# A change to a kernel

A Trainium2 kernel in raw Bass. Each change is traced through the code before it is run; then its result is given, and at the end why.

## The inputs

The reference program's inputs, by name, type and shape:

~~~text
x: float32 [3125, 64]
src: int32 [100000]
dst: int32 [100000]
edge_attr_64: float32 [100000, 64]
edge_type_8: int32 [100000]
edge_weight: float32 [100000]
L0_gnn_W0: float32 [64, 64]
L0_gnn_b0: float32 [64]
L0_gnn_a0: float32 [1, 128]
L0_gnn_ab0: float32 [1]
L0_gnn_W1: float32 [64, 64]
L0_gnn_b1: float32 [64]
L0_gnn_a1: float32 [1, 128]
L0_gnn_ab1: float32 [1]
L0_gnn_W2: float32 [64, 64]
L0_gnn_b2: float32 [64]
L0_gnn_a2: float32 [1, 128]
L0_gnn_ab2: float32 [1]
L1_gnn_u: float32 [16, 64]
L1_gnn_W1a: float32 [128, 128]
L1_gnn_b1a: float32 [128]
L1_gnn_W1b: float32 [128, 64]
L1_gnn_b1b: float32 [64]
L1_gnn_W2a: float32 [192, 128]
L1_gnn_b2a: float32 [128]
L1_gnn_W2b: float32 [128, 64]
L1_gnn_b2b: float32 [64]
L2_gnn_weight: float32 [8, 64, 64]
L2_gnn_self_loop_w: float32 [64, 64]
L3_gnn_W1p: float32 [128, 64]
L3_gnn_b1p: float32 [128]
L3_gnn_W1n: float32 [128, 64]
L3_gnn_b1n: float32 [128]
L3_gnn_W2p: float32 [64, 128]
L3_gnn_b2p: float32 [64]
L3_gnn_W2n: float32 [64, 128]
L3_gnn_b2n: float32 [64]
~~~

## The kernel

This version passes the check below. Parts that the changes do not touch are left out, as marked.

~~~python
import concourse.bass as bass
from concourse import mybir
from contextlib import ExitStack, contextmanager
FP32 = mybir.dt.float32
FP16 = mybir.dt.float16
BF16 = mybir.dt.bfloat16
UINT8 = mybir.dt.uint8
INT32 = mybir.dt.int32
INT16 = mybir.dt.int16
ALU = mybir.AluOpType
ACT = mybir.ActivationFunctionType
AX = mybir.AxisListType
P = 128
N = 3125
# ... lines 15 to 18 left out
TN = 125
NT = N // TN
NPAD = NT * P
ET = 784
# ... lines 23 to 25 left out
BATCH = 4
PRE_JOBS = 8
ET_LOADED = NT * PRE_JOBS * BATCH
# ... lines 29 to 32 left out
NTRIPLE = BINS // SLOTS
NCHUNK = NTRIPLE * NT
NTILE = NCHUNK * SLOTS
LEFT = NTILE * P
FIRST_FETCH = 5
NSLOT = LEFT + EPAD + 2 * P
FIELD = H + 3
REC = H + 7
# ... lines 41 to 46 stand in the diff
MOVED_SEARCH = (10, 8, 8)
SHIFT_BLOCKS, BLOCK_GROUPS = 5, 5
MOVED_DENSE = (range(24), range(23), range(23))
WIN = 25
NWIN = N // WIN
GROUP_WIN = 5
GROUP = GROUP_WIN * WIN
NGROUP = N // GROUP
# ... lines 55 to 100 left out
def semaphores(nc, tag):
    held = []
    def sem(name):
        held.append(nc.alloc_semaphore(f"{tag}_{name}"))
        return held[-1]
    yield sem
    nc.clear_and_free_semaphores(held)
    nc.all_engine_barrier()
class Chain:
    def __init__(self, eng, sem):
        self.eng, self.sem, self.n = eng, sem, 0
# ... lines 112 to 132 left out
class Program:
    def __init__(self, nc, ctx, dram):
        self.nc, self.ctx, self.dram = nc, ctx, dram
        sb = self.sb
        self.x = sb("x", [P, NT, D])
        self.h = sb("h", [P, NT, D])
        self.acc = sb("acc", [P, NT, FIELD])
        self.ident = sb("ident", [P, P])
        self.ident16 = sb("ident16", [P, P], FP16)
        self.lane = sb("lane", [P, RELS])
        self.minus_lane = sb("minus_lane", [P, 1])
        self.bin_lane = sb("bin_lane", [P, BIN_ROWS])
        self.bin_first = sb("bin_first", [P, BINS])
        self.all_rows = sb("all_rows", [P, NT, P], INT16)
        self.tile_first = sb("tile_first", [P, NT, SLOTS])
        self.left_tiles = sb("left_tiles", [1, 1], INT32)
        self.idx = sb("idx", [P, ET_LOADED], INT32)
        self.zero_idx = sb("zero_idx", [P, 2], INT32)
        self.zero_rec = sb("zero_rec", [P, REC])
        self.dinv = sb("dinv", [P, NT, 2])
        self.d_low = sb("d_low", [P, NT])
        self.per_node = sb("per_node", [P, 4, NT])
        self.var = sb("var", [P, NT, 2])
        self.std = sb("std", [P, NT, 2])
        self.ones = sb("ones", [P, P])
        self.z = sb("z", [P, NT, ZROW])
        self.table = sb("table", [P, NT, H])
        self.node_midT = sb("node_midT", [P, NB * P])
        self.node_out = sb("node_out", [P, NB, D])
        self.big = sb("big", [P, NT, H])
        self.weight = {}
        for name, rows, cols in WEIGHTS:
            self.weight[name] = sb("w_" + name, [rows, cols])
        self.psum = ctx.enter_context(nc.psum_tensor("psum", [P, 8, 512], FP32))
        dram_rows = lambda name, rows, cols: nc.dram_tensor(name, (rows, cols), FP32, kind="Internal").ap()
        self.slots = dram_rows("slots", NSLOT, REC)
        self.recs = nc.dram_tensor("recs", (P, NT * STAGED * BATCH, REC), FP32, kind="Internal").ap()
        self.edge_rows = dram_rows("edge_rows", NPAD, H)
        self.x_rows = dram_rows("x_rows", NPAD, D)
        self.piece_rows = nc.dram_tensor("piece_rows", (NPAD, 3 * D), BF16, kind="Internal").ap()
        self.near_rows = dram_rows("near_rows", NPAD, D + 2)
        self.far_rows = dram_rows("far_rows", NPAD, H)
        self.term_rows = dram_rows("term_rows", NPAD, H)
        self.hot_rows = nc.dram_tensor("hot_rows", (NCHUNK, P, SLOTS * P), BF16, kind="Internal").ap()
    def place_slots(self):
        sb = self.sb
        self.slot_lo = sb("slot_lo", [P, NTILE], FP16)
        self.slot_key = sb("slot_key", [P, NTILE])
        self.slot_row = sb("slot_row", [P, NCHUNK], INT32)
        self.slot_dst = sb("slot_dst", [P, NTILE])
        self.slot_w = sb("slot_w", [P, NTILE, 2])
    def sb(self, name, shape, dtype=FP32):
        return self.ctx.enter_context(self.nc.sbuf_tensor(name, shape, dtype))
# ... lines 186 to 192 left out
def score_weights(k, chain, out, product, layer):
    v = k.nc.vector
    chain.link(v.memset(out[:, :], 0.0))
    v.tensor_copy(out[0:D, 0:D], k.weight[f"W0{layer}"][:, :])
    v.memset(out[D:D + 1, D:D + 1], 1.0)
    chain.link(v.tensor_copy(out[D:D + 1, 0:D], k.weight[f"b_0{layer}"][D:D + 1, :]))
    for j, name in enumerate(("a_src", "a_dst")):
        chain.link(v.tensor_tensor(product[:, :], out[:, 0:D], k.weight[f"{name}{layer}"][0:D + 1, :], ALU.mult))
        chain.link(v.tensor_reduce(out[:, D + 1 + j:D + 2 + j], product[:, :], AX.X, ALU.add))
def edge_slots(k, att, meta, keys):
    nc, d = k.nc, k.dram
    with ExitStack() as ctx, semaphores(nc, "es") as sem:
        sb = lambda name, shape, dt=FP32: ctx.enter_context(nc.sbuf_tensor("es_" + name, shape, dt))
# ... lines 206 to 208 left out
        marked, squared = sem("marked"), sem("squared")
# ... lines 210 to 232 left out
        mask, count = sb("mask", [P, 2, ET]), sb("count", [P, 2, ET])
# ... lines 234 to 237 left out
        total, before = sb("total", [P, 1]), sb("before", [P, 2])
# ... lines 239 to 247 left out
        with nc.Block() as block:
            @block.sync
            def _(sp):
# ... lines 251 to 263 left out
                for c in range(0, NCHUNK, FILL):
                    to = k.slots[c * SLOTS * P:(c + FILL) * SLOTS * P, :]
                    sp.dma_start(to.rearrange("(p s) f -> p (s f)", p=P), flat[:, 0:per]).then_inc(k.filled, 16)
            @block.scalar
            def _(act):
                act.wait_ge(ends_ready, 1)
                act.dma_start(att.ends[0, :].rearrange("(p t) -> p t", t=7), low[:, :]).then_inc(ends_out, 16)
                act.dma_start(att.ends[1, :].rearrange("(p t) -> p t", t=7), high[:, :]).then_inc(ends_out, 16)
                act.wait_ge(ends_out, 32)
                act.dma_start(all_low[:, :], att.ends[0, :].partition_broadcast(P)).then_inc(ends_in, 16)
                act.dma_start(all_high[:, :], att.ends[1, :].partition_broadcast(P)).then_inc(ends_in, 16)
                act.wait_ge(loaded, 4 * 16)
                nc.scalar.activation(meta[:, 0:ET, 1], w[:, :], ACT.Relu).then_inc(marked, 1)
                nc.scalar.activation(meta[:, 0:ET, 2], w[:, :], ACT.Relu, scale=-1.0).then_inc(marked, 1)
# ... lines 278 to 302 left out
            def _(pool):
# ... lines 304 to 318 left out
                nc.gpsimd.memset(meta[:, ET:, :], 0.0)
# ... lines 320 to 324 left out
                for j in range(2):
                    nc.gpsimd.dma_start(att.ranges[j, :].rearrange("(p o) -> p o", o=1), ends[0:NWIN, 2 + j:3 + j])\
                        .then_inc(ranges_out, 16)
                pool.wait_ge(ranges_out, 32)
                nc.gpsimd.dma_start(ranges[:, 0:2, :], att.ranges.rearrange("(o a) b -> o a b", o=1)).then_inc(ranges_in, 16)
            @block.vector
            def _(dve):
                v, chain = nc.vector, Chain(dve, step)
                v.memset(k.big[:, :, :], 0.0).then_inc(cleared, 1)
# ... lines 334 to 352 left out
                v.tensor_copy(keys.ramp[:, :], ramp_i[:, :])
                v.tensor_copy(keys.base[:, :], base_i[:, :])
                chain.link(v.tensor_copy(first_t[:, 0:1], first_t_i[:, :]))
                v.tensor_scalar(first_t[:, 1:2], first_t[:, 0:1], WIN - 1.0, None, ALU.add)
                v.memset(keys.s[:, ET:], -1.0)
                v.memset(keys.t[:, ET:], -1.0)
# ... lines 359 to 363 left out
                v.scalar_tensor_tensor(keys.t[:, 0:ET], high_part[:, :], -float(TN), plain_src[:, :], ALU.mult, ALU.add)
                chain.link(v.scalar_tensor_tensor(keys.s[:, 0:ET], high_part[:, :], float(WIN), plain_dst[:, :],
                                                  ALU.mult, ALU.add))
                magic_round(v, chain, window[:, :], plain_dst[:, :], 1.0 / WIN, -0.48)
                chain.link(v.scalar_tensor_tensor(keys.s[:, 0:ET], window[:, :], float(COLS - WIN), keys.s[:, 0:ET],
# ... lines 369 to 377 left out
                v.scalar_tensor_tensor(meta[:, 0:ET, 3], s_tile[:, :], pad, src[:, :], ALU.mult, ALU.add)
                chain.link(v.scalar_tensor_tensor(meta[:, 0:ET, 4], d_tile[:, :], pad, dst[:, :], ALU.mult, ALU.add))
                chain.link(v.tensor_scalar(meta[:, 0:ET, 4], meta[:, 0:ET, 4], 1.0, None, ALU.add))
                chain.link(v.tensor_copy(meta[:, 0:ET, 5], type_i[:, :]))
                chain.link(v.scalar_tensor_tensor(meta[:, 0:ET, 6], d_bin[:, :], -float(SPAN), dst[:, :], ALU.mult, ALU.add))
                chain.link(v.scalar_tensor_tensor(meta[:, 0:ET, 6], meta[:, 0:ET, 5], float(SPAN), meta[:, 0:ET, 6],
                                                  ALU.mult, ALU.add))
                v.memset(meta[:, 0:ET, 0], 1.0)
# ... lines 386 to 421 left out
                unused = (mask[:, 0, :], mask[:, 1, :], count[:, 0, :], count[:, 1, :])
# ... lines 423 to 435 left out
                for i in range(NT + 1):
                    if i >= 1:
                        dve.wait_ge(counted, i)
                        v.copy_predicated(rank[:, :], mask[:, (i - 1) % 2, :].bitcast(INT32),
                                          count[:, (i - 1) % 2, :]).then_inc(chosen, 1)
                    if i < NT:
                        dve.wait_ge(masked, i + 1)
                        v.tensor_tensor_scan(count[:, i % 2, :], same[:, :], mask[:, i % 2, :], carry[:, i:i + 1],
# ... lines 444 to 470 left out
                chain.link(v.tensor_copy(keys.win_bounds[:, :], ranges[:, 2, :]))
# ... lines 472 to 478 left out
            def _(pe):
# ... lines 480 to 487 left out
                for n, tiles in enumerate(batches):
                    for j, t in enumerate(tiles):
# ... lines 490 to 494 left out
                    for j, t in enumerate(tiles):
# ... lines 496 to 503 left out
class StagedRows:
    def __init__(self, k, sem):
        self.k = k
        flat = k.h[:, :, :].rearrange("p t c -> p (t c)")
        size = BATCH * REC
        places = (flat[:, 0:size], flat[:, size:2 * size], k.node_midT[:, 0:size])
        self.rows = [a.rearrange("p (t c) -> p t c", c=REC) for a in places]
        self.moved_in = [sem(f"moved_in{y}") for y in range(RING)]
        self.scattered = [sem(f"scattered{y}") for y in range(RING)]
        self.loads = self.moves = 0
    def load(self, sp):
        i, y = self.loads, self.loads % RING
        if i >= RING:
            sp.wait_ge(self.scattered[y], i // RING * (16 * BATCH))
        sp.dma_start(self.rows[y], self.k.recs[:, i * BATCH:(i + 1) * BATCH, :]).then_inc(self.moved_in[y], 16)
        self.loads += 1
    def scatter(self, pool):
        i, y, k = self.moves, self.moves % RING, self.k
        pool.wait_ge(self.moved_in[y], i // RING * 16 + 16)
        for t in range(BATCH):
            at = (i // STAGED * PRE_JOBS + DIRECT + i % STAGED) * BATCH + t
            pool.indirect_dma_start(k.slots, bass.IndirectOffsetOnAxis(k.idx[:, at:at + 1], 0),
                                    self.rows[y][:, t, :], None).then_inc(self.scattered[y], 16)
        self.moves += 1
    def finish(self, pool):
# ... lines 529 to 541 stand in the diff
        at = slice(y * MARK_LOADS, (y + 1) * MARK_LOADS)
        sp.dma_start(self.marks_now[:, at, :], by_group[:, at, :]).then_inc(self.marks_in[y], 16)
class Keys:
    def __init__(self, k, ctx, sem):
        self.k = k
        rows = lambda j, a: a[0:D, :, :].rearrange("p t c -> p (t c)")[:, j * BATCH * P:(j + 1) * BATCH * P]
        self.attr = [rows(j, k.table) if j < 6 else rows(j - 6, k.h) for j in range(PRE_JOBS)]
        self.attr_in = [sem(f"attr_in{j}") for j in range(PRE_JOBS)]
        sb = lambda name, shape, dt=FP32: ctx.enter_context(k.nc.sbuf_tensor("keys_" + name, shape, dt))
        self.s, self.t = sb("s", [P, ET + PAD_TILES]), sb("t", [P, ET + PAD_TILES])
        self.base = sb("base", [P, NWIN])
        self.ramp, self.win_bounds = sb("ramp", [P, COLS], FP16), sb("win_bounds", [1, NWIN], INT32)
    def load_attr(self, queue, g, j):
        first = (g * PRE_JOBS + j) * (BATCH * P)
        queue.dma_start(self.attr[j], self.k.dram["edge_attr_64"][:, first:first + BATCH * P]).then_inc(self.attr_in[j], 16)
def build_counts(k, att, meta, keys):
    nc = k.nc
    PS_SETS, SIDE_BANKS = 2, 4
    with ExitStack() as ctx:
        sb = lambda name, shape, dt=FP32: ctx.enter_context(nc.sbuf_tensor("bc_" + name, shape, dt))
        key_s, key_t, base_s, ramp, win_bounds = keys.s, keys.t, keys.base, keys.ramp, keys.win_bounds
        sem = ctx.enter_context(semaphores(nc, "bc"))
        lead_ready, lead_used = sem("lead_ready"), sem("lead_used")
        next_ready, next_used = sem("next_ready"), sem("next_used")
# ... lines 566 to 572 stand in the diff
        lead_t = [early[:, y * FIRST + LEAD * COLS:(y + 1) * FIRST].rearrange("p (u c) -> p u c", c=P) for y in range(2)]
        next_s, next_t = sb("next_s", [P, 2, NEXT, COLS], FP16), sb("next_t", [P, 2, NEXT, P], FP16)
# ... lines 575 to 581 stand in the diff
        direct_made, staged_made = sem("direct_made"), sem("staged_made")
        rec_out = [sem(f"rec_out{j}") for j in range(STAGED)]
        side_done, side_taken = sem("side_done"), sem("side_taken")
# ... lines 585 to 592 left out
        def count_cols(g):
            first = g % 2 * GROUP
            return counts[:, g // 2 % 2, :, first:first + GROUP]
        ALL_JOBS = NGROUP * SIDES + PRE_JOBS - SIDES + NMARK
# ... lines 597 to 605 left out
        def last_marks(i):
            job = NGROUP * SIDES + i + PRE_JOBS - SIDES
            return job, 2 * PS_SETS + job % SIDE_BANKS
        def window_range(eng, at):
            word = eng.value_load(win_bounds[0:1, at:at + 1], min_val=PACK * 0 + 1, max_val=PACK * ET + ET // MORE)
            bound = "edge_slots bounds it"
            first = nc.s_assert_within(word >> 9, 0, ET, skip_runtime_bounds_check_because=bound)
            return first, nc.s_assert_within(word & (PACK - 1), 1, ET // MORE, skip_runtime_bounds_check_because=bound)
        def block_count(eng):
            done = nc.alloc_registers("blocks", engines=(eng.engine,))
            nc.regs_mov(done, 1)
            return done, lambda: nc.snap(done, engines=(eng.engine,), min_val=1, max_val=1 + NWIN * ET // MORE)
        with nc.Block() as block:
            @block.vector
            def _(dve):
# ... lines 621 to 632 left out
                done, blocks = block_count(dve)
                for at in range(NWIN):
# ... lines 635 to 642 left out
                    before = blocks()
# ... lines 644 to 651 left out
            def _(pe):
                def products(y, tiles, from_s, from_t, start, used):
# ... lines 654 to 670 left out
                def turn_marks(g, i, job, bank, mark_sum=False):
# ... lines 672 to 674 left out
                    for t in range(a, b):
                        last = nc.tensor.matmul(k.psum[0:GROUP, bank, (t - a) * P:(t - a + 1) * P], above[:, t, :],
# ... lines 677 to 681 left out
                done, blocks = block_count(pe)
                for at in range(NWIN):
# ... lines 684 to 690 left out
                    products(y, LEAD, lead_s[z], lead_t[z], True, lead_used)
                    pe.wait_ge(next_ready, at + 1)
                    products(y, NEXT, next_s[:, z, :, :], next_t[:, z, :, :], False, next_used)
                    before = blocks()
                    with pe.Fori(0, steps) as i:
                        pe.wait_ge(more_ready, before + i)
                        pe.sem_inc(fence, 1)
                        products(y, MORE, more_s, more_t, False, more_used)
# ... lines 699 to 702 left out
                    for n, x in enumerate(sides(g, w)):
# ... lines 704 to 707 left out
                for i in range(NMARK):
                    turn_marks(NGROUP - 1, i, *last_marks(i))
            @block.scalar
            def _(act):
                def take_window(g, w):
                    act.wait_ge(summed, g * GROUP_WIN + w + 1)
                    if w == 0 and g % 2 == 0 and g >= 4:
                        act.wait_ge(counts_out[g // 2 % 2], g // 4 * 16)
# ... lines 716 to 720 left out
                def take_rec(g, j):
# ... lines 722 to 728 left out
                                         ACT.Copy).then_inc(side_taken, 1)
                    first = (g * PRE_JOBS + j) * BATCH
                    nc.scalar.activation(rec[:, j, :, H:REC], meta[:, first:first + BATCH, :], ACT.Copy)\
# ... lines 732 to 740 stand in the diff
                    act.wait_ge(evacuated, (g + 1) * GROUP_WIN)
                    nc.scalar.activation(above[:, :, :], count_cols(g), ACT.Sign).then_inc(above_ready, 1)
                nc.scalar.preload_act_table(ACT.Copy)
                for g in range(NGROUP):
# ... lines 745 to 752 left out
                for i in range(NMARK):
                    take_marks(NGROUP - 1, i, *last_marks(i))
            @block.gpsimd
            def _(pool):
                pool.wait_ge(k.filled, 16 * (NCHUNK // FILL))
# ... lines 758 to 760 left out
                for g in range(NGROUP):
# ... lines 762 to 773 left out
            def _(sp):
                by_source = att.counts.rearrange("(t p) c -> p t c", p=P)
                def store_rec(g, j):
                    if j < DIRECT:
                        sp.wait_ge(direct_made, g * DIRECT + j + 1)
                    else:
                        sp.wait_ge(staged_made, g * STAGED + j - DIRECT + 1)
                        first = (g * STAGED + j - DIRECT) * BATCH
# ... lines 782 to 788 stand in the diff
                    cols = (g + 1) * GROUP - first
                    sp.dma_start(by_source[:, :, first:first + cols], counts[:, y, :, 0:cols]).then_inc(counts_out[y], 16)
                for g in range(NGROUP):
                    for j in REC_ORDER:
                        store_rec(g, j)
                        if g + 1 < NGROUP:
                            keys.load_attr(sp, g + 1, j)
                    if g:
                        store_marks(g - 1)
                    if g % 2 or g == NGROUP - 1:
                        store_counts(g)
                store_marks(NGROUP - 1)
# ... lines 801 to 807 stand in the diff
    nc = k.nc
# ... lines 809 to 814 stand in the diff
        shift_2 = k.big[:, :, :].rearrange("p t c -> p (t c)")
        marks, marks_in, staged = att.marks_now, att.marks_in, att.staged
        s_all = k.psum_cols(0, GROUP, NPAD)
        s_max, e_top, e_max = (sb(n, [GROUP, NGROUP]) for n in ("s_max", "e_top", "e_max"))
        shifts = sb("shifts", [P, SHIFT_BLOCKS, 2, BLOCK_GROUPS])
        shifts_t = sb("shifts_t", [2 * BLOCK_GROUPS, SHIFT_BLOCKS, P])
        s_low, s_rest = sb("s_low", [P, NT]), sb("s_rest", [P, NT])
        counts, probs = sb("counts", [P, N]), sb("probs", [P, N])
        tops = sb("tops", [P, NPAD])
        products = (tops[0:GROUP, :], k.acc[0:GROUP, :, :].rearrange("p t c -> p (t c)")[:, 0:NPAD])
        nodes_of = lambda a: a.rearrange("p (t c) -> p t c", c=P)[:, :, 0:TN]
        chunk = [slice(a, b) for a, b in zip(CUTS, CUTS[1:])]
        least_in, least_out, scored, spread = sem("least_in"), sem("least_out"), sem("scored"), sem("spread")
        marks_used, step = sem("marks_used"), sem("step")
        shifts_made, shifts_turned, shifts_copied = sem("shifts_made"), sem("shifts_turned"), sem("shifts_copied")
        rows_out = sem("rows_out")
        shifts_in = [sem(f"shifts_in{y}") for y in range(SHIFT_BLOCKS)]
# ... lines 832 to 844 left out
        with nc.Block() as block:
            @block.sync
            def _(sp):
                def load_counts(s, c):
# ... lines 849 to 854 stand in the diff
                for c in range(NQ):
                    load_counts(0, c)
                for _ in range(MOVED_SEARCH[layer] - len(late[1:])):
                    staged.load(sp)
                for s in range(NT):
                    for c in range(NQ):
                        if c == 1 and s in MOVED_DENSE[layer]:
                            staged.load(sp)
# ... lines 863 to 866 left out
            def _(dve):
# ... lines 868 to 870 left out
                if layer:
# ... lines 872 to 874 left out
                    for j, to in enumerate((s, d)):
# ... lines 876 to 886 left out
                chain.link(v.tensor_scalar(k.d_low[:, :], d, k.weight[f"b_att{layer}"][:, :], low, ALU.add, ALU.add))
# ... lines 888 to 891 left out
                if layer:
# ... lines 893 to 895 left out
                if not last_layer:
                    v.memset(floor[0:D, :], 0.0)
                    v.memset(floor[D:D + 1, :], 1e-16)
# ... lines 899 to 916 stand in the diff
                        v.scalar_tensor_tensor(shifts[0:GROUP, y, 1, :], d_group, SLOPE, e_max[:, at],
                                               ALU.mult, ALU.subtract).then_inc(shifts_made, 1)
                def top(s, c):
# ... lines 920 to 923 left out
                def mask(s, c):
                    cols = chunk[c]
                    dve.wait_ge(raised, s * NQ + c + 1 + NQ)
                    dve.wait_ge(counts_in[c], s * 16 + 16)
                    dve.wait_ge(used, s * NQ + c + 1)
# ... lines 929 to 940 stand in the diff
                        mask(*back(s, c))
                mask(NT - 1, NQ - 2)
                mask(NT - 1, NQ - 1)
# ... lines 944 to 955 left out
            def _(act):
# ... lines 957 to 961 left out
                def take_sums(c):
                    act.wait_ge(used, (NT - 1) * NQ + c + 1 + NQ)
                    cols = slice(CUTS[c], LAST_HALF if c == NQ - 1 else CUTS[c + 1])
                    if last_layer:
                        nc.scalar.activation(sums_t[:, cols], sums[:, cols], ACT.Copy).then_inc(sums_taken, 1)
                    else:
# ... lines 968 to 981 stand in the diff
                if not last_layer:
                    act.wait_ge(w_ready, 1)
                for s in range(NT):
# ... lines 985 to 989 left out
            def _(pool):
                for _ in range(MOVED_SEARCH[layer] + len(MOVED_DENSE[layer])):
                    staged.scatter(pool)
                if last_layer:
                    staged.finish(pool)
            @block.tensor
            def _(pe):
# ... lines 997 to 1000 left out
                                 start=True, stop=True).then_inc(least_out, 1)
                pe.wait_ge(scored, 1)
                for t in range(NT):
# ... lines 1004 to 1013 stand in the diff
                def add_up(s, c):
                    pe.wait_ge(masked, s * NQ + c + 1 + NQ)
# ... lines 1016 to 1033 left out
                if layer:
# ... lines 1035 to 1045 left out
def edge_fetches(kind):
    return {"edges": range(0), "near": range(0), "far": range(FIRST_FETCH, NCHUNK, 2)}[kind]
def looked_columns(kind):
    return lambda c: (SLOTS - 1 if c in edge_fetches(kind) else SLOTS) * P
def edge_pass(k, tag, kind, pieces, table, width, cols, sem, ring, aside=None, act_aside=None):
# ... lines 1051 to 1056 left out
    FETCH_NO, FETCH_SLOTS = {c: n for n, c in enumerate(FETCHES)}, 6
# ... lines 1058 to 1061 left out
    with ExitStack() as ctx:
        sb = lambda name, shape, dt=FP32: ctx.enter_context(nc.sbuf_tensor(f"{tag}_{name}", shape, dt))
# ... lines 1064 to 1086 left out
        left_dst = k.big[:, :, :].rearrange("p t c -> p (t c)").bitcast(BF16)[:, 0:NPAD].rearrange("p (t c) -> p t c", c=P)
# ... lines 1088 to 1105 left out
        with nc.Block() as block:
            @block.sync
            def _(sp):
# ... lines 1109 to 1118 left out
                def store_hot(b):
                    for c in range(b * FILL, (b + 1) * FILL):
# ... lines 1121 to 1123 left out
                if edges:
                    for b in range(NCHUNK // FILL):
                        if b >= LOADS:
                            sp.wait_ge(rows_taken, (b - LOADS + 1) * FILL)
                        done = b * FILL - (LOADS + 1) * FILL
# ... lines 1129 to 1135 left out
                    for b in range(NCHUNK // FILL - LOADS + 1, NCHUNK // FILL):
                        store_hot(b)
                    for y in range(HOT_SLOTS):
                        sp.wait_ge(hot_io[y], 16 * len(range(y, NCHUNK, HOT_SLOTS)))
                else:
                    for n in range(NCHUNK):
# ... lines 1142 to 1159 left out
            def _(pool):
# ... lines 1161 to 1168 left out
                for n, c in enumerate(FETCHES):
# ... lines 1170 to 1183 left out
            def _(dve):
                v, chain = nc.vector, Chain(dve, step)
                def describe(b):
                    got = rec[:, b % LOADS, :, :]
                    at = slice(b * FILL * SLOTS, (b + 1) * FILL * SLOTS)
                    i, triple = b * FILL % NT, b * FILL // NT
                    from_bin = k.bin_first[:, triple * SLOTS:(triple + 1) * SLOTS].unsqueeze(1).broadcast_to([P, FILL, SLOTS])
                    by_chunk = lambda a: a.rearrange("p (t s) -> p t s", s=SLOTS)
                    dve.wait_ge(rec_in[b % LOADS], 16 * (b // LOADS + 1))
                    first = k.tile_first[:, i:i + FILL, :].rearrange("p t s -> p (t s)")
# ... lines 1194 to 1196 left out
                    v.tensor_copy(k.slot_row[:, b * FILL:(b + 1) * FILL], by_chunk(got[:, :, H + 3])[:, :, SLOTS - 1])
                    v.tensor_tensor(k.slot_lo[:, at], got[:, :, H + 3], first, ALU.subtract).then_inc(described, 1)
                def hot_target(c):
                    if c >= DST_SLOTS:
                        dve.wait_ge(added, c - DST_SLOTS + 1)
                    if edges and c % FILL == 0:
                        dve.wait_ge(described, c // FILL + 1)
# ... lines 1204 to 1217 left out
                def message(c):
                    got = looked(c)
                    if edges:
                        if c >= SUM_SLOTS:
                            dve.wait_ge(msg_made, c - SUM_SLOTS + 1)
                        part = c % FILL * SLOTS
                        v.tensor_tensor(sums[:, c % SUM_SLOTS, :, :], got, rec[:, c // FILL % LOADS, part:part + SLOTS, 0:FIELD],
# ... lines 1225 to 1369 left out
            def _(pe):
                def spell(c):
                    pe.wait_ge(described, c // FILL + 1)
# ... lines 1373 to 1460 left out
        sb = lambda name, shape, dt=FP32: ctx.enter_context(nc.sbuf_tensor(f"{tag}_{name}", shape, dt))
# ... lines 1462 to 1740 left out
class StepPhase:
    def __init__(self, k, tag):
        self.k, self.tag = k, tag
        self.inputs, self.w_out, self.mid_bias, self.cols = [], None, None, 0
        self.before = self.prepare = self.complete = self.take = self.finish = None
        self.pool_prepare = None
        self.first_roots = 0
        self.value = self.parts = self.rest = None
        self.stores, self.loads = [], None
        self.fold = False
    def steps(self, i):
        return slice(i * NB, (i + 1) * NB)
    def build(self, signal):
# ... lines 1754 to 1765 left out
        with ExitStack() as ctx:
            sem = lambda name: signal(f"{tag}_{name}")
            step, staged, turned, copied = sem("step"), sem("staged"), sem("turned"), sem("copied")
# ... lines 1769 to 1797 left out
            with nc.Block() as block:
# ... lines 1799 to 1829 left out
                def _(pe):
                    def turn(i):
                        if self.prepare or self.pool_prepare:
                            pe.wait_ge(staged, i + 1)
# ... lines 1834 to 1933 left out
                def _(pool):
                    if self.pool_prepare:
                        pool.wait_ge(self.begun, 1)
                        for i in range(NSTEP):
                            self.pool_prepare(i).then_inc(staged, 1)
# ... lines 1939 to 1949 left out
def norm_sums(phase, chain, i, signal):
    k, v, at = phase.k, phase.k.nc.vector, phase.steps(i)
    mean, spread, h, square = k.per_node[:, 0, at], k.per_node[:, 1, at], k.h[:, at, :], k.big[:, at, 0:D]
# ... lines 1953 to 1963 left out
class Ring:
    FIRST_RECORDS, RECORD_LOADS, HOT_SLOTS = 3, 5, 8
    def __init__(self, k, ctx, sem, tag, edges=False, hot_cols=None):
        sb = lambda name, shape, dt=FP32: ctx.enter_context(k.nc.sbuf_tensor(f"{tag}_{name}", shape, dt))
        self.k, self.edges = k, edges
        self.hot_cols = hot_cols or (lambda c: SLOTS * P)
        self.rows_in, self.rows_stores = sem("rows_in"), 0
        self.left_rec, self.left_in = sb("left_rec", [P, REC]), sem("left_in")
        self.hot_src = sb("hot_src", [P, self.HOT_SLOTS, SLOTS * P], BF16)
        self.hot_io = [sem(f"hot_io{y}") for y in range(self.HOT_SLOTS)]
        if edges:
            self.rec = sb("rec", [P, self.RECORD_LOADS, FILL * SLOTS, REC])
            self.rec_in = [sem(f"rec_in{y}") for y in range(self.RECORD_LOADS)]
    def load_records(self, sp, b):
        first, at = b * FILL * SLOTS * P, b % self.RECORD_LOADS
        source = self.k.slots[first:first + FILL * SLOTS * P, :]
# ... lines 1980 to 2000 left out
def edge_table(k, pieces, sem, ring):
# ... lines 2002 to 2017 left out
    phase.before, phase.prepare, phase.take = before, prepare, take
    phase.complete = lambda dve, chain, i: norm_rows(phase, chain, i).then_inc(phase.staged, 1)
    phase.value, phase.rest = (lambda i: k.table[:, phase.steps(i), :]), (lambda i: k.big[:, phase.steps(i), :])
# ... lines 2021 to 2023 left out
def node_mlp(k, pieces, sem, ring):
# ... lines 2025 to 2048 left out
    phase.before, phase.pool_prepare, phase.take = before, pool_prepare, take
    phase.finish = lambda dve, chain, i: norm_rows(phase, chain, i)
    phase.value, phase.rest = (lambda i: k.x[:, phase.steps(i), :]), (lambda i: k.big[:, phase.steps(i), 0:D])
# ... lines 2052 to 2056 left out
def near_table(k, pieces, sem, ring):
    phase, v = StepPhase(k, "st"), k.nc.vector
    phase.inputs, phase.w_out, phase.cols = [(lambda t: k.x[:, t, :], D, None)], k.weight["Wself"][:, :], D
    def before(dve, chain):
        parts, rest = [pieces[:, :, n, D:D + 2] for n in range(3)], k.big[:, :, D:D + 2]
# ... lines 2062 to 2078 left out
    phase.before, phase.take, phase.loads = before, take, loads
    phase.finish = lambda dve, chain, i: norm_rows(phase, chain, i)
    phase.value, phase.rest = (lambda i: k.x[:, phase.steps(i), :]), (lambda i: k.big[:, phase.steps(i), 0:D])
# ... lines 2082 to 2090 left out
def gcn_mid(k, pieces, sem, ring):
# ... lines 2092 to 2104 left out
    phase.before, phase.take = before, take
    phase.prepare = lambda dve, chain, i: gcn_sum(phase, chain, i, minus).then_inc(phase.staged, 1)
    phase.value, phase.rest = (lambda i: k.table[:, phase.steps(i), :]), (lambda i: k.big[:, phase.steps(i), :])
# ... lines 2108 to 2124 left out
    phase.before, phase.take = before, take
# ... lines 2126 to 2128 left out
INPUTS = {
    "x": [NPAD, D], "src": [P, ET], "dst": [P, ET], "dst_rows": [ET // 7, 7, P],
    "src_rank": [P, ET], "dst_rank": [P, ET], "type_rank": [P, ET], "weight_rank": [P, ET],
    "edge_attr_64": [D, ET_LOADED * P],
}
for layer in range(3):
    INPUTS.update({f"L0_gnn_W{layer}": [D, D], f"L0_gnn_b{layer}": [D], f"L0_gnn_a{layer}": [2, D],
                   f"L0_gnn_ab{layer}": [1]})
# ... lines 2137 to 2141 left out
    "L3_gnn_b2p": [D], "L3_gnn_b2n": [D],
})
INTS = ("src", "dst", "dst_rows", "src_rank", "dst_rank", "type_rank")
# ... lines 2145 to 2161 stand in the diff
            edge_table(k, pieces, sem, ring)
            def node_sums(pool):
                pool.tensor_copy(k.z[:, :, 0:D], k.x[:, :, :])
                pool.tensor_tensor(k.h[:, :, :], k.x[:, :, :], over_tiles(k.weight["b_2b"][:, :], NT), ALU.add)
            edge_pass(k, "ep", "edges", pieces, k.edge_rows, H, FIELD, sem, ring, aside=node_sums)
        with nc.sbuf_tensor("node_pieces", [P, NT, 3, D], BF16) as pieces, ExitStack() as held, semaphores(nc, "rp") as sem:
            ring = Ring(k, held, sem, "rp", hot_cols=relation_hot_cols)
            node_mlp(k, pieces, sem, ring)
            relation_pass(k, pieces, sem, ring)
        with nc.sbuf_tensor("near_pieces", [P, NT, 3, D + 2], BF16) as pieces, ExitStack() as held, semaphores(nc, "sp") as sem:
            ring = Ring(k, held, sem, "sp", hot_cols=looked_columns("near"))
# ... lines 2173 to 2179 left out
            edge_pass(k, "sp", "near", pieces, k.near_rows, D + 2, H, sem, ring, act_aside=far_terms)
        with nc.sbuf_tensor("far_pieces", [P, NT, 3, H], BF16) as pieces, ExitStack() as held, semaphores(nc, "sq") as sem:
            ring = Ring(k, held, sem, "sq", hot_cols=looked_columns("far"))
            gcn_mid(k, pieces, sem, ring)
            edge_pass(k, "sq", "far", pieces, k.far_rows, H, H, sem, ring)
        with semaphores(nc, "gf") as sem:
            gcn_finish(k, out, sem)
def layout(inputs):
# ... lines 2188 to 2200 left out
    got["x"] = got["x"].reshape(NPAD, D)
# ... lines 2202 to 2208 left out
    got["edge_attr_64"] = np.zeros((D, ET_LOADED, P), attr.dtype)
    got["edge_attr_64"][:, :ET] = attr.reshape(P, ET, D).transpose(2, 1, 0)
    got["edge_attr_64"] = got["edge_attr_64"].reshape(D, ET_LOADED * P)
# ... lines 2212 to 2220 left out
    return {name: got.get(name, a.get(name)) for name in INPUTS}
def kernel(**inputs):
# ... lines 2223 to 2226 left out
    dram = {name: nc.dram_tensor("in_" + name, tuple(shape), INT32 if name in INTS else FP32, kind="ExternalInput").ap()
            for name, shape in INPUTS.items()}
    out = nc.dram_tensor("out", (NPAD, D), FP32, kind="ExternalOutput").ap()
    program(nc, dram, out)
    return run(nc, [arrays], core_ids=[0]).results[0]["out"].reshape(NT, P, D)[:, :TN].reshape(N, D)
~~~

## The check

Each version is built for the chip and then run in the instruction-level simulator with its race detector on. The run must end, and the outputs must be finite and agree with the reference within bounds. A version can fail by a data race, a semaphore race, a deadlock, NaN or inf, wrong values, a read of memory that it has not written, or a refusal by the build. The simulator fills memory that was never written with NaN and refuses most reads of bytes that still belong to an earlier tile.

## Change 1, to the kernel above

~~~diff
--- before.py
+++ after.py
@@ -41,6 +41,7 @@
 META = REC - H
 RING = 3
 MARK_LOADS = 5
+FIRST_HELD = 20
 FILL = 5
 DIRECT = 4
 STAGED = PRE_JOBS - DIRECT
@@ -529,13 +530,18 @@
         for y in range(RING):
             pool.wait_ge(self.scattered[y], 16 * BATCH * len(range(y, self.moves, RING)))
 class Attention:
-    def __init__(self, k):
+    def __init__(self, k, ctx, sem):
         nc = k.nc
         self.counts = nc.dram_tensor("edge_counts", (NPAD, NPAD), FP32, kind="Internal").ap()
         self.marks = nc.dram_tensor("edge_marks", (N, NPAD), UINT8, kind="Internal").ap()
         self.shift_rows = nc.dram_tensor("shift_rows", (SHIFT_BLOCKS, 2, N // SHIFT_BLOCKS), FP32, kind="Internal").ap()
         self.ends = nc.dram_tensor("tile_ends", (2, ET), FP32, kind="Internal").ap()
         self.marks_in, self.marks_now = [], None
+        self.marks_out = sem("marks_out")
+        self.last_marks = ctx.enter_context(nc.sbuf_tensor("last_marks", [GROUP, NPAD], UINT8))
+        in_big = k.big[0:GROUP, :, :].rearrange("p t c -> p (t c)").bitcast(UINT8)
+        self.held = {g: in_big[:, n * NPAD:(n + 1) * NPAD] for n, g in enumerate(range(FIRST_HELD, NGROUP - 1))}
+        self.held[NGROUP - 1] = self.last_marks[:, :]
         self.ranges = nc.dram_tensor("tile_ranges", (2, NWIN), FP32, kind="Internal").ap()
     def load_marks(self, sp, y):
         by_group = self.marks.rearrange("(g p) c -> p g c", p=GROUP)
@@ -566,7 +572,7 @@
         more_ready, more_used = sem("more_ready"), sem("more_used")
         summed, evacuated, above_ready, fence = sem("summed"), sem("evacuated"), sem("above_ready"), sem("fence")
         ident_ready = sem("ident_ready")
-        counts_out, marks_out = [sem("counts_out0"), sem("counts_out1")], sem("marks_out")
+        counts_out, marks_out = [sem("counts_out0"), sem("counts_out1")], att.marks_out
         early = k.acc[:, :, :].rearrange("p t c -> p (t c)").bitcast(FP16)
         FIRST = LEAD * (COLS + P)
         lead_s = [early[:, y * FIRST:y * FIRST + LEAD * COLS].rearrange("p (u c) -> p u c", c=COLS) for y in range(2)]
@@ -575,7 +581,6 @@
         more_s, more_t = sb("more_s", [P, MORE, COLS], FP16), sb("more_t", [P, MORE, P], FP16)
         counts, above = sb("counts", [P, 2, NT, 2 * GROUP]), sb("above", [P, NT, GROUP], FP16)
         ident = sb("ident", [P, P], FP16)
-        marks = sb("marks", [GROUP, NPAD], UINT8)
         ps = [k.psum_cols(2 * y, P, COLS) for y in range(PS_SETS)]
         rec = sb("rec", [P, PRE_JOBS, BATCH, REC])
         attr, attr_in = keys.attr, keys.attr_in
@@ -732,9 +737,14 @@
                         .then_inc(direct_made if j < DIRECT else staged_made, 1)
                 def take_marks(g, i, job, bank):
                     a, b = MARK_CHUNKS[i]
-                    if i == 0 and g:
+                    if i == 0 and 0 < g < FIRST_HELD:
                         act.wait_ge(marks_out, g * 16)
+                    if i == 0 and g == FIRST_HELD:
+                        act.wait_ge(k.filled, 16 * (NCHUNK // FILL))
+                    if i == 0 and g == NGROUP - 1:
+                        act.wait_ge(marks_out, FIRST_HELD * 16)
                     act.wait_ge(side_done, job + 1)
+                    marks = att.held.get(g, att.last_marks[:, :])
                     nc.scalar.activation(marks[:, a * P:b * P], k.psum[0:GROUP, bank, 0:(b - a) * P], ACT.Copy)\
                         .then_inc(side_taken, 1)
                 def find_above(g):
@@ -782,7 +792,8 @@
                         sp.dma_start(k.recs[:, first:first + BATCH, :], rec[:, j, :, :]).then_inc(rec_out[j - DIRECT], 16)
                 def store_marks(g):
                     sp.wait_ge(side_taken, (g + 1) * SIDES + PRE_JOBS if g < NGROUP - 1 else ALL_JOBS)
-                    sp.dma_start(att.marks[g * GROUP:(g + 1) * GROUP, :], marks[:, :]).then_inc(marks_out, 16)
+                    sp.dma_start(att.marks[g * GROUP:(g + 1) * GROUP, :], att.held.get(g, att.last_marks[:, :]))\
+                        .then_inc(marks_out, 16)
                 def store_counts(g):
                     sp.wait_ge(evacuated, (g + 1) * GROUP_WIN)
                     y, first = g // 2 % 2, g // 2 * 2 * GROUP
@@ -801,7 +812,7 @@
                 pairs = (NGROUP + 1) // 2
                 for y in range(2):
                     sp.wait_ge(counts_out[y], 16 * len(range(y, pairs, 2)))
-                sp.wait_ge(marks_out, 16 * NGROUP)
+                sp.wait_ge(marks_out, 16 * FIRST_HELD)
                 for j in range(STAGED):
                     sp.wait_ge(rec_out[j], 16 * NGROUP)
 def attention_layer(k, layer, att):
@@ -809,6 +820,8 @@
     tag, last_layer = f"a{layer}", layer == 2
     PER_BANK = 7
     BLOCK_NODES = BLOCK_GROUPS * GROUP
+    blocks = [SHIFT_BLOCKS - 1, *range(SHIFT_BLOCKS - 1)] if layer == 0 else list(range(SHIFT_BLOCKS))
+    groups = [g for y in blocks for g in range(y * BLOCK_GROUPS, (y + 1) * BLOCK_GROUPS)]
     with ExitStack() as ctx, semaphores(nc, tag) as sem:
         sb = lambda name, shape, dt=FP32: ctx.enter_context(nc.sbuf_tensor(f"{tag}_{name}", shape, dt))
         shift_1 = k.table[:, :, :].rearrange("p t c -> p (t c)")
@@ -849,6 +862,8 @@
                     sp.dma_start(counts[:, chunk[c]], att.counts[s * P:(s + 1) * P, chunk[c]]).then_inc(counts_in[c], 16)
                 late = range(NGROUP // MARK_LOADS) if layer == 0 else ()
                 for y in late:
+                    if y == FIRST_HELD // MARK_LOADS:
+                        sp.wait_ge(att.marks_out, 16 * NGROUP)
                     att.load_marks(sp, y)
                     if y:
                         staged.load(sp)
@@ -899,18 +914,21 @@
                     score_weights(k, chain, w_next, w_score, layer + 1)
                     dve.sem_inc(w_ready, 1)
                 dve.wait_ge(spread, 1)
-                for g in range(NGROUP):
-                    if layer == 0 and g % MARK_LOADS == 0:
+                for n, g in enumerate(groups):
+                    if layer == 0 and g < FIRST_HELD and g % MARK_LOADS == 0:
                         dve.wait_ge(marks_in[g // MARK_LOADS], 16)
-                    if g >= 2:
-                        dve.wait_ge(marks_used, g - 1)
-                    v.tensor_tensor_reduce(out=nodes_of(products[g % 2]), in0=nodes_of(marks[:, g, :]), in1=nodes_of(s_all),
+                    if layer == 1 and g == FIRST_HELD:
+                        dve.wait_ge(marks_in[g // MARK_LOADS], 16)
+                    if n >= 2:
+                        dve.wait_ge(marks_used, n - 1)
+                    group = att.held[g] if layer == 0 and g in att.held else marks[:, g, :]
+                    v.tensor_tensor_reduce(out=nodes_of(products[n % 2]), in0=nodes_of(group), in1=nodes_of(s_all),
                                            scale=1.0, scalar=0.0, op0=ALU.mult, op1=ALU.max,
                                            accum_out=s_max[:, g:g + 1]).then_inc(marks_used, 1)
                     if g % BLOCK_GROUPS == BLOCK_GROUPS - 1:
                         y, at = g // BLOCK_GROUPS, slice(g + 1 - BLOCK_GROUPS, g + 1)
                         d_group = k.d_low[0:GROUP, at]
-                        dve.wait_ge(marks_used, g + 1)
+                        dve.wait_ge(marks_used, n + 1)
                         chain.link(v.tensor_tensor(e_top[:, at], s_max[:, at], d_group, ALU.add))
                         chain.link(v.scalar_tensor_tensor(e_max[:, at], e_top[:, at], SLOPE, e_top[:, at], ALU.mult, ALU.max))
                         v.tensor_tensor(shifts[0:GROUP, y, 0, :], d_group, e_max[:, at], ALU.subtract)
@@ -929,12 +947,12 @@
                     v.scalar_tensor_tensor(probs[:, cols], tops[:, cols], 1.0, counts[:, cols], ALU.min, ALU.mult)\
                         .then_inc(masked, 1)
                 for c in range(NQ):
+                    if c == 2:
+                        mask(0, 0)
+                        mask(0, 1)
                     for y in range(CUTS[c] // BLOCK_NODES, -(-CUTS[c + 1] // BLOCK_NODES)):
                         dve.wait_ge(shifts_in[y], 32)
                     top(0, c)
-                    if c == 2:
-                        mask(0, 0)
-                        mask(0, 1)
                 for s in range(1, NT):
                     for c in range(NQ):
                         top(s, c)
@@ -968,14 +986,16 @@
                         nc.scalar.activation(sums_t[:, cols], sums[:, cols], ACT.Relu, bias=floor[:, 0:1])\
                             .then_inc(sums_taken, 1)
                 nc.scalar.preload_act_table(ACT.Exp)
-                for y in range(SHIFT_BLOCKS):
-                    act.wait_ge(shifts_turned, y + 1)
+                if layer == 0:
+                    act.wait_ge(att.marks_out, 16 * NGROUP)
+                for n, y in enumerate(blocks):
+                    act.wait_ge(shifts_turned, n + 1)
                     nc.scalar.activation(shifts_t[:, y, :], k.psum[0:2 * BLOCK_GROUPS, 7, 0:P], ACT.Copy)\
                         .then_inc(shifts_copied, 1)
-                    act.wait_ge(shifts_copied, y + 1)
+                    act.wait_ge(shifts_copied, n + 1)
                     act.dma_start(att.shift_rows[y, :, :].rearrange("a (g p) -> (a g) p", p=GROUP), shifts_t[:, y, 0:GROUP])\
                         .then_inc(rows_out, 16)
-                    act.wait_ge(rows_out, 16 * (y + 1))
+                    act.wait_ge(rows_out, 16 * (n + 1))
                     for to, row in ((shift_1, 0), (shift_2, 1)):
                         act.dma_start(to[:, y * BLOCK_NODES:(y + 1) * BLOCK_NODES],
                                       att.shift_rows[y, row, :].partition_broadcast(P)).then_inc(shifts_in[y], 16)
@@ -1004,10 +1024,10 @@
                     last = nc.tensor.transpose(k.psum[:, t // 4, t % 4 * P:t % 4 * P + P],
                                                k.z[:, t, D + 1:D + 2].broadcast_to([P, P]), k.ident[:, :])
                 last.then_inc(spread, 1)
-                for y in range(SHIFT_BLOCKS):
-                    pe.wait_ge(shifts_made, y + 1)
-                    if y:
-                        pe.wait_ge(shifts_copied, y)
+                for n, y in enumerate(blocks):
+                    pe.wait_ge(shifts_made, n + 1)
+                    if n:
+                        pe.wait_ge(shifts_copied, n)
                     nc.tensor.transpose(k.psum[0:2 * BLOCK_GROUPS, 7, 0:P],
                                         shifts[:, y, :, :].rearrange("p a g -> p (a g)"), k.ident[:, :])\
                         .then_inc(shifts_turned, 1)
@@ -2145,17 +2165,19 @@
 def program(nc, dram, out):
     with ExitStack() as ctx:
         k = Program(nc, ctx, dram)
-        with ExitStack() as early, semaphores(nc, "fl") as sem:
-            k.filled = sem("filled")
-            meta = early.enter_context(nc.sbuf_tensor("meta", [P, ET_LOADED, META], FP32))
-            att, keys = Attention(k), Keys(k, early, sem)
-            edge_slots(k, att, meta, keys)
-            build_counts(k, att, meta, keys)
-        with nc.sbuf_tensor("marks_now", [GROUP, NGROUP, NPAD], UINT8) as att.marks_now, semaphores(nc, "am") as sem:
-            att.marks_in = [sem(f"marks_in{y}") for y in range(NGROUP // MARK_LOADS)]
-            att.staged = StagedRows(k, sem)
-            for layer in range(3):
-                attention_layer(k, layer, att)
+        with ExitStack() as marked, semaphores(nc, "mk") as mark_sem:
+            att = Attention(k, marked, mark_sem)
+            with ExitStack() as early, semaphores(nc, "fl") as sem:
+                k.filled = sem("filled")
+                meta = early.enter_context(nc.sbuf_tensor("meta", [P, ET_LOADED, META], FP32))
+                keys = Keys(k, early, sem)
+                edge_slots(k, att, meta, keys)
+                build_counts(k, att, meta, keys)
+            with nc.sbuf_tensor("marks_now", [GROUP, NGROUP, NPAD], UINT8) as att.marks_now, semaphores(nc, "am") as sem:
+                att.marks_in = [sem(f"marks_in{y}") for y in range(NGROUP // MARK_LOADS)]
+                att.staged = StagedRows(k, sem)
+                for layer in range(3):
+                    attention_layer(k, layer, att)
         k.place_slots()
         with nc.sbuf_tensor("edge_pieces", [P, NT, 3, FIELD], BF16) as pieces, ExitStack() as held, semaphores(nc, "ep") as sem:
             ring = Ring(k, held, sem, "ep", edges=True)
~~~

### Trace

1. The hunks in order.
 - `FIRST_HELD = 20` is new.
 - `Attention.__init__` now allocates `marks_out`, `last_marks` [125, 3200] UINT8, and `held`. Groups 20..23 live in `k.big` and group 24 in `last_marks`.
 - `build_counts` uses `att.marks_out` and drops its own `marks`.
 - `take_marks` gets new waits and targets; `store_marks` takes its source from `held`.
 - The closing SP wait falls from 16*NGROUP to 16*FIRST_HELD.
 - `attention_layer` gets `blocks` and `groups`; layer 0 runs block 4 first.
 - SP waits for `marks_out` 400 before mark load 4.
 - DVE uses position `n` for the products and `marks_used`, and reads held groups directly. The layer 1 wait on `marks_in[4]` is new.
 - `mask(0, 0)` and `mask(0, 1)` move ahead of chunk 2's shift waits.
 - ACT waits 400 before the shift loop; ACT and PE count by `n`.
 - `program` nests the scopes under `mk`.

2. Sizes. NT = 25, NPAD = 3200, NGROUP = 25. `range(20, 24)` gives four slices of 3200 bytes, 12800 bytes in all. `k.big` has 25*H*4 bytes. H is on an omitted line, but `shift_2` needs 3125 columns of `big`, so H is at least 125. At H = 128 the capacity is exactly 12800. The slices start at partition 0. ACT copies PSUM to SBUF as UINT8, as the removed `marks` did. DVE reads a 2-D slice through `nodes_of`, with one PSUM input, `s_all`. No operand fault is visible.

3. Space. The 3200 bytes of `last_marks` replace `marks` in `build_counts`, but they are new during `edge_slots` and attention. Attention also has `marks_now` at 80000 bytes and `counts`, `probs`, `tops` at 12500, 12500 and 12800. The weight list, ZROW and NB are left out, so the total cannot be formed. This stays a small risk.

4. Do the ACT writes into `big` at group 20 collide with the zero source? `v.memset(k.big...)` feeds the `flat` DMAs that increment `k.filled`. ACT waits `k.filled` >= 16*(NCHUNK // FILL), the total of all fills, before group 20. The total leaves no ambiguity. Keys' attributes use `table` and `h`, the lead buffers use `acc`, and the next and more buffers are tensors of their own. This closes on the printed lines.

5. `last_marks` for g = 1..19. `take_marks(g, 0)` waits `marks_out` >= 16*g. Can store g have been issued already? It waits for `side_taken` past group g's own takes, so only stores 0..g-1 exist. At g = 1 the value is 16, at g = 10 it is 160, at g = 19 it is 304. Each wait equals everything issued, so each is exact. After g = 19, stores 0..18 are known to have landed.

6. Groups 20..23. `take_marks(20, 0)` waits only for `k.filled`; 21, 22 and 23 have no added wait. Each writes its own part of `big`. SP issues `store_marks(19)`, then `store_marks(20)` once `side_taken` reaches 21*SIDES + PRE_JOBS. Does anything between them show that store 19 has finished? SP's waits there are `staged_made`, `direct_made` and `side_taken`, and none of those shows that store 19 has landed. In the version before the change, `take_marks(20, 0)` waited 320 and made that link. It is now gone.

7. Group 24. `if i == 0 and g == NGROUP - 1: act.wait_ge(marks_out, FIRST_HELD * 16)` is to protect `last_marks` from store 19, which reads it. By then `side_taken` allows stores 20, 21 and 22 to be issued, all incrementing the same `marks_out`. Stores 0..18 give 304. The other 16 can come from store 19, from a later store, or from a mix of their per-engine increments. The Trainium skill's DMA page says completion is not FIFO per issuing engine. It adds that two DMAs in flight on one semaphore can let a partial wait pass before the earlier one has landed. Could their single SP queue order them? The same page denies that for completion. So 320 does not prove store 19 complete.

8. The closing wait is `sp.wait_ge(marks_out, 16 * FIRST_HELD)` with 25 stores issued. Increments of stores 20..24 can meet it in place of store 19's. Layer 0 then issues mark load 3, covering groups 15..19, without another `marks_out` wait; the 400 wait stands only at y == 4. The DRAM rows of group 19, 2375..2499, are among those that load 3 reads. Loads 0..2 need only groups 0..14, which step 5 covers.

9. Waits for 400 on SP and ACT equal the total, so they are exact. ACT's stands before the DMA writes into `shift_2`, so the stores out of `big` are done. `marks_out` is cleared at the exit of `mk`, after both waits. That part closes.

10. Are held marks overwritten by `shift_2` before DVE reads them? In layer 0 `groups` is 20..24, 0..19. At g = 24, n = 4, DVE waits `marks_used` >= 5 before `shifts_made` becomes 1. PE, ACT and the DMAs into `big` follow that. All four reads of `big` are finished. Later blocks read only `marks_now`, which closes it.

11. Counters. For n = 0, 1 there is no product wait. At n = 2 the wait is 1, at n = 24 it is 23. Block ends wait 5, 10, 15, 20, 25. PE and ACT count 1..5 over `blocks` = 4, 0, 1, 2, 3, while `shifts_in[y]` is still indexed by y. In layer 0, `marks_in[0..3]` are waited at g = 0, 5, 10, 15. In layer 1, `marks_in[4]` is waited at g = 20, and layer 2 inherits that. No fault here.

12. Moved masks. `mask(0, 0)` and `mask(0, 1)` need `raised` for tops 0 and 1, which DVE has already issued at c == 2. `counts_in` comes from SP, which waits on nothing from those masks. ACT's shift DMAs need only `shifts_made`, already given. The producers of `raised` and `used` are left out. On the printed lines no cycle appears, and the order of masks is unchanged.

13. Weighing. The waits of steps 7 and 8 ask for 20 of up to 25 stores on a shared semaphore, with no `marks_out` wait between store 19 and stores 20 to 23. ACT's wait at group 24 is met first. Its direct nature is a wait that different increments can meet. The other DMA streams mostly carry one semaphore per slot (`rec_out`, `counts_out`, `moved_in`), which fits a check that objects to partial counts. A checker that orders stores of one queue would accept it, and that remains the doubt. The forecast is a semaphore race at the wait for 320.

Verdict before the run: it fails with a semaphore race (chance of passing: 33 in 100).

### Result

The version failed with a semaphore race.

~~~text
SemaphoreRace: Activation (I-24454) waits for semaphore $100 mk_marks_out >= 320, which can be met by SP (I-26265) (incremented it to 320) and also by SP (I-26333) (incremented it to 368): on hardware the wait may pass after either.
~~~

## Trying a fix

Step 7 found it: `mk_marks_out` >= 320 is Activation's wait at group 24; I-26265, reaching 320, is store 19, and I-26333, reaching 368, is store 22. Stores 20 to 24 need their own semaphore, which also makes step 8's closing wait exact.

~~~diff
--- before.py
+++ after.py
@@ -538,5 +538,5 @@
         self.ends = nc.dram_tensor("tile_ends", (2, ET), FP32, kind="Internal").ap()
         self.marks_in, self.marks_now = [], None
-        self.marks_out = sem("marks_out")
+        self.marks_out, self.held_out = sem("marks_out"), sem("held_out")
         self.last_marks = ctx.enter_context(nc.sbuf_tensor("last_marks", [GROUP, NPAD], UINT8))
         in_big = k.big[0:GROUP, :, :].rearrange("p t c -> p (t c)").bitcast(UINT8)
@@ -794,5 +794,5 @@
                     sp.wait_ge(side_taken, (g + 1) * SIDES + PRE_JOBS if g < NGROUP - 1 else ALL_JOBS)
                     sp.dma_start(att.marks[g * GROUP:(g + 1) * GROUP, :], att.held.get(g, att.last_marks[:, :]))\
-                        .then_inc(marks_out, 16)
+                        .then_inc(marks_out if g < FIRST_HELD else att.held_out, 16)
                 def store_counts(g):
                     sp.wait_ge(evacuated, (g + 1) * GROUP_WIN)
@@ -864,5 +864,5 @@
                 for y in late:
                     if y == FIRST_HELD // MARK_LOADS:
-                        sp.wait_ge(att.marks_out, 16 * NGROUP)
+                        sp.wait_ge(att.held_out, 16 * (NGROUP - FIRST_HELD))
                     att.load_marks(sp, y)
                     if y:
@@ -988,5 +988,5 @@
                 nc.scalar.preload_act_table(ACT.Exp)
                 if layer == 0:
-                    act.wait_ge(att.marks_out, 16 * NGROUP)
+                    act.wait_ge(att.held_out, 16 * (NGROUP - FIRST_HELD))
                 for n, y in enumerate(blocks):
                     act.wait_ge(shifts_turned, n + 1)
~~~

`marks_out` now receives exactly 20 stores, so both waits for 320 need every one of them, store 19 included. The five held stores give `held_out` 80, the total that SP and ACT wait for in layer 0 before load 4 and before the writes into `shift_2`. One more semaphore is allocated and no space is added. What remains is a second fault behind left-out lines, such as a use of `big` or the producers of `raised`; that risk looks small. Chance of passing: 86 in 100.

The patched version passed the check.

The run confirms that the check accepts both waits for 320 once stores 20 to 24 count on `held_out`; the patched version was not run on a chip. The patch cures the fault and gives up no overlap. "Stores 20 to 24 need their own semaphore" is too strong: an SP wait for `marks_out` 320 before store 20 would also order them. No run tested the closing wait alone.

## Why change 1 failed

A wait for less than the total proves which DMAs have landed only where the later increments are ordered after it, or after the increments that it counted. The Trainium skill's DMA page gives the ground: completion is not FIFO per issuing engine. Before the change, `take_marks` waited `g * 16` at every group, so each store had landed before the next could be issued.

Two DMAs in flight on one semaphore can let a partial wait pass early.

The trace in hindsight. The forecast before the first run was right, and step 7 decided it. Its list of stores 20, 21 and 22 is one short: store 23 waits for `side_taken` 24*SIDES + PRE_JOBS, which is the number of jobs before the first marks job of group 24, so it too can be issued before ACT's wait passes. Step 8's second fault, SP's closing wait for 16*FIRST_HELD, is absent from the patched version, since only twenty stores now reach `marks_out`; no run reported it by itself. The first result settles step 13's doubt whether the checker takes one queue's order as enough; it does not. Step 12 says that ACT's shift DMAs need only `shifts_made`; in layer 0 they also come after the wait for `marks_out` 400, which is harmless because those stores wait for nothing in the attention layer. Step 4 says that it closes on the printed lines, but the definition of `flat` is left out. Step 2 (the value of H), step 3, that part of step 4 and part of step 12 rested on left-out lines; the pass closes them for the simulator.

To carry over. When a change removes the per-round waits that kept one DMA in flight on a semaphore, check every remaining wait for less than the total: later DMAs on that semaphore can fill its count, even from the same queue, unless they are ordered after the wait or after the increments that it counted.
